# A change to a kernel

A Trainium2 kernel in raw Bass for eight cores. Each change is traced through the code before it is run; then its result is given, and at the end why.

## The inputs

From the reference program:

~~~python
kernel_name = 'mk_conv_attn_hybrid_d4_conv_nchw256_r2_7b7df3'
~~~

The reference program's inputs, by name, type and shape, before any split over the cores:

~~~text
x: float32 [4, 128, 32, 32]
L0_conv_w_qkv: float32 [384, 128]
L0_conv_b_qkv: float32 [384]
L1_conv_theta_w: float32 [64, 128]
L1_conv_theta_b: float32 [64]
L1_conv_phi_w: float32 [64, 128]
L1_conv_phi_b: float32 [64]
L1_conv_g_w: float32 [64, 128]
L1_conv_g_b: float32 [64]
L1_conv_W_w: float32 [128, 64]
L1_conv_W_b: float32 [128]
L1_conv_bn_gamma: float32 [128]
L1_conv_bn_beta: float32 [128]
L2_attn_w_qkv: float32 [128, 3072]
L2_attn_w_proj: float32 [1024, 128]
L2_attn_b_proj: float32 [128]
L2_ffn_router_w: float32 [8, 128]
L2_ffn_w1: float32 [8, 128, 128]
L2_ffn_b1: float32 [8, 128]
L2_ffn_w2: float32 [8, 128, 128]
L2_ffn_b2: float32 [8, 128]
L3_attn_W_in: float32 [584, 128]
L3_attn_conv_w: float32 [320, 4]
L3_attn_conv_b: float32 [320]
L3_attn_dt_bias: float32 [8]
L3_attn_A_log: float32 [8]
L3_attn_Dp: float32 [8]
L3_attn_gnorm_w: float32 [256]
L3_attn_norm_w: float32 [128]
L3_attn_W_out: float32 [128, 256]
L3_ffn_Wg: float32 [128, 8]
L3_ffn_bg: float32 [8]
L3_ffn_W1: float32 [8, 128, 512]
L3_ffn_b1: float32 [8, 512]
L3_ffn_W2: float32 [8, 512, 128]
L3_ffn_b2: float32 [8, 128]
~~~

## The kernel

This version passes the check below. Parts that the changes do not touch are left out, as marked.

~~~python
from contextlib import ExitStack
import concourse.bass as bass
from concourse import mybir
ALU = mybir.AluOpType
ACT = mybir.ActivationFunctionType
AX = mybir.AxisListType
F32 = mybir.dt.float32
BF16 = mybir.dt.bfloat16
F32R = mybir.dt.float32r
ds = bass.ds
CORES = 8
P = 128
B, C, HH, WW = 4, 128, 32, 32
N = HH * WW
T = B * N
TT = 512
NT = T // TT
# ... lines 18 to 26 left out
GROUPS = B * NB
# ... lines 28 to 57 left out
def build(nc, A, out):
    ctx = ExitStack()
    with ctx:
# ... lines 61 to 66 left out
        ps = ctx.enter_context(nc.psum_tensor("ps", [P, 8, 512], F32))
# ... lines 68 to 113 left out
        gst = sb("gst", [P, B, 2, 6], where=sA)
        gmv = sb("gmv", [P, B, 2], where=sA)
        gmean = sb("gmean", [P, B], where=sA)
        gdev = sb("gdev", [P, B], where=sA)
        gvar = sb("gvar", [P, B], where=sA)
        gstd = sb("gstd", [P, B], where=sA)
        grstd = sb("grstd", [P, B], where=sA)
# ... lines 121 to 133 left out
        th = sb("th", [P, B, HALF], where=sB)
        phi_low = sb("phi_low", [P, B * MK], where=sB)
        pgmax = sb("pgmax", [P, B * MK], where=sB)
        pg = sb("pg", [P, B * MK], where=sB)
        gT = sb("gT", [P, B * MK // P, P], where=sB)
# ... lines 139 to 143 left out
        WY = sb("WY", [P, B, 2, 2, HALF // 2], where=sB)
        bst = sb("bst", [P, NT, 6], where=sB)
# ... lines 146 to 254 left out
        after = sb_top("after", [P, P])
# ... lines 256 to 302 left out
        th_mm, th_out, pg_mm, pg_out, pg_ready, gT_mm, gT_out = (sem(n) for n in (
            "th_mm", "th_out", "pg_mm", "pg_out", "pg_ready", "gT_mm", "gT_out"))
        f_mm, f_max, f_exp, rsum1_ready, p1_norm, t1_mm = (sem(n) for n in (
            "f_mm", "f_max", "f_exp", "rsum1_ready", "p1_norm", "t1_mm"))
        d_phi = [sem(f"d_phi{b}") for b in range(B)]
# ... lines 308 to 339 left out
        FIRST, OTHERS = slice(0, 1), slice(1, B)
# ... lines 341 to 394 left out
        def pieces_at(n):
# ... lines 396 to 398 left out
            return now + [(b + 1, m) for m in ahead.get(i, ()) if b + 1 < B]
        def pad_at(n):
            b, i = divmod(n, NB)
            return b + 1 if b + 1 < B and i == (5 if b == 0 else 2) else None
        @block.sync
        def _(sp):
# ... lines 405 to 412 left out
            for b in range(1, B):
# ... lines 414 to 416 left out
            for b in range(B):
# ... lines 418 to 432 left out
        def _(pe):
            def stage1():
                wait_loaded(pe, 0)
                def group_means(k, images, step):
# ... lines 437 to 440 left out
                    else:
                        pe.matmul(ps[:, 6, B + images.start:B + images.stop], group4[:], gvar[:, images], start=True, stop=True)\
                          .then_inc(gst_mm, 1)
                def project(b, n):
                    bank = 6 + n % 2
                    kind, piece = PIECE_ORDER[n][0], int(PIECE_ORDER[n][1])
                    wait(pe, w3l_ready, 2 * (b - 1))
                    wait(pe, xpad_ready, 2 * b + (1 if kind == "q" else 2))
                    wait(pe, pj0_out, PIECES * b + n - 1)
                    if kind == "k":
                        mm = pe.matmul(ps[:, bank, 0:SIDE * WIN], w0[:, P:2 * P],
                                       xband[:, b % 2, 2 * piece, :, :].rearrange("p x y -> p (x y)"), start=True, stop=True)
                        if piece == KPIECES - 1:
                            mm = pe.matmul(ps[:, bank, SIDE * WIN:SIDE * (WIN + BS)].rearrange("p (x y) -> p x y", y=BS),
                                           w0[:, P:2 * P], xband[:, b % 2, NB - 1, :, BS:WIN], start=True, stop=True)
                    else:
                        for m in range(4):
                            mm = pe.matmul(ps[:, bank, m * P:(m + 1) * P].rearrange("p (x y) -> p x y", y=BS), w0[:, 0:P],
                                           xband[:, b % 2, 4 * piece + m, 2:2 + WW, 2:2 + BS], start=True, stop=True)
                    mm.then_inc(pj0_mm, 1)
# ... lines 461 to 469 left out
                def scores(n):
                    b, i = divmod(n, NB)
                    wait(pe, qm_ready, n + 1)
                    wait(pe, pj0_out, PIECES * b + NEEDED[i])
                    wait(pe, sub_done, n - 1)
                    pe.matmul(ps[:, n % 2, :], identb[:], wmask[:, (i > 0) + (i == NB - 1), :], start=True, stop=False)
                    for s, j in enumerate(ORDER):
                        for half in (slice(0, P // 2), slice(P // 2, P)):
                            mm = pe.matmul(ps[half, n % 2, s * KB:(s + 1) * KB].rearrange("p (x y) -> p x y", y=WIN),
                                           qm[half, n % 2, j, :, :].rearrange("p h q -> p (h q)"),
                                           k0[half, b % 2, BS * j:BS * j + WIN, BS * i:BS * i + WIN],
                                           start=False, stop=(s == NB - 1))
                    mm.then_inc(s0_ready, 1)
# ... lines 483 to 497 left out
                    mm.then_inc(v0_mm, 1)
                def weighted(n):
                    wait(pe, pt_out, n + 1)
                    wait(pe, v0_out, n + 1)
                    wait(pe, od_out, n)
                    for m in range(NB // 2):
                        for u in range(2):
                            keys = slice(u * KB, (u + 1) * KB)
                            mm = pe.matmul(ps[:, 4 + u, m * P:(m + 1) * P], vw[keys, n % 2, m, :], probT[keys, n % 2, m, :],
                                           start=True, stop=True)
                    mm.then_inc(pv0_done, 1)
                for step in range(2):
                    group_means(0, FIRST, step)
                for m in range(4):
                    project(0, m)
                pe.wait_ge(d_const, 16 * (len(W_CONST) + 1))
                pe.wait_ge(casts_ready, 2)
                for n in range(GROUPS + LAG0):
                    old = n - LAG0
                    if old >= 0:
                        transposes(old)
                        values(old)
                    if n in FOLD_AT:
                        fold(FOLD_AT.index(n))
                    if n in (3, 4):
                        group_means(1, OTHERS, n - 3)
                    if n < GROUPS:
                        for b, m in pieces_at(n):
                            project(b, m)
                        scores(n)
                    if old >= 0:
                        weighted(old)
                end_stage(pe, 0)
            def idle(n, bank):
                for m in range(n):
                    pe.matmul(ps[:, bank, :].rearrange("p (m q) -> p m q", q=P), identb[:], identb[:].unsqueeze(1).broadcast_to([P, 4, P]),
                              start=True, stop=True)
            def stage2(k):
                wait_loaded(pe, 1)
                def theta(b):
                    wait(pe, th_out, b - 1)
                    for hf in range(2):
                        mm = pe.matmul(ps[hf * CI:(hf + 1) * CI, b % 2, :], thw[:], X[:, b * N + hf * HALF:b * N + (hf + 1) * HALF],
                                       start=True, stop=True)
                    mm.then_inc(th_mm, 1)
                def project(s):
                    wait(pe, pg_out, s - 3)
                    pe.matmul(ps[:, 2 + s % 4, :], pgw[:], X[:, s * TT:(s + 1) * TT], start=True, stop=True).then_inc(pg_mm, 1)
                def outward_g(b):
                    wait(pe, pg_ready, b + 1)
                    wait(pe, gT_out, b - 1)
                    for m in range(MK // P):
                        mm = pe.matmul(ps[:, 6 + b % 2, m * P:(m + 1) * P], pg[CI:2 * CI, b * MK + m * P:b * MK + (m + 1) * P],
                                       ww[CI:2 * CI, :], start=True, stop=True)
                    mm.then_inc(gT_mm, 1)
                def scores(u):
                    b, part = divmod(u, 2)
                    wait(pe, f_exp, 4 * (u - 1))
                    if part == 0:
                        pe.wait_ge(d_phi[b], 16)
                    for i in range(2):
                        for hf, keys in enumerate((pg, phi_low)):
                            rows = slice(hf * CI, (hf + 1) * CI)
                            q = slice(part * 2 * P + i * P, part * 2 * P + (i + 1) * P)
                            mm = pe.matmul(ps[:, 2 * (u % 2) + hf, i * MK:(i + 1) * MK], th[rows, b, q],
                                           keys[rows, b * MK:(b + 1) * MK], start=True, stop=True)
                    mm.then_inc(f_mm, 1)
                def transposes(u):
                    wait(pe, p1_norm, u + 1)
                    wait(pe, p1_out[0], u)
                    wait(pe, p1_out[1], u)
                    for m in range(MK // P):
                        for t in range(4):
                            mm = pe.transpose(ps[:, 4 + m, t * P:(t + 1) * P], prob1[:, u % 2, t, m * P:(m + 1) * P], ident[:])
                        mm.then_inc(t1_mm, 1)
                def weighted(u):
                    wait(pe, p1_out[0], u + 1)
                    wait(pe, p1_out[1], u + 1)
                    wait(pe, wy_out, u - 1)
                    for m in range(MK // P):
# ... lines 578 to 593 stand in the diff
                        scores(u + 1)
                    if u >= 1:
                        weighted(u - 1)
                    if u < NT:
                        transposes(u)
                idle(20, 0)
                end_stage(pe, k)
            def norm(c, k, src, cols, rms=False, moe=None):
                base, back = NORM_TILES[c], NORM_BACK[c]
                tiles = TT // P
                spare = 4 if rms else 6
                one = len(cols) == 1
                if c == 0:
                    pe.wait_ge(centre_ready, 1)
                if moe:
                    wait_loaded(pe, MOE1 if moe is moe1 else MOE2)
                for i, x in enumerate(cols):
                    pe.matmul(ps[:, i, :], centre[:], src[:, x], start=True, stop=True).then_inc(mean_mm, 1)
                for i in range(len(cols)):
                    idle(3 if one else 1 - i, spare)
                    pe.wait_ge(sq_done, base + i + 1)
                    for m in range(tiles):
                        mm = pe.matmul(ps[:, 2 + i, m:m + 1], sq[:, i, m * P:(m + 1) * P], avg[:, 0:1], start=True, stop=True)
                    mm.then_inc(var_mm, 1)
                def spread(dst, inverses, i):
                    for m in range(tiles):
                        mm = pe.matmul(ps[:, dst, m * P:(m + 1) * P], inverses[:, i, m:m + 1].broadcast_to([P, P]), ident[:],
                                       start=True, stop=True)
                    return mm
                idle(3, spare)
                if rms:
                    for i in range(len(cols)):
                        pe.wait_ge(rms_ready, i + 1)
                        spread(6 + i, rmsr, i).then_inc(rms_mm, 1)
                for i in range(len(cols)):
                    if rms and i == 0:
                        continue
                    pe.wait_ge(rstd_ready, base + i + 1)
                    spread(4 + i, rstd, i).then_inc(rb_mm, 1)
                if moe:
                    for i, x in enumerate(cols):
                        pe.wait_ge(xn_done, NORM_OUT[c] + i + 1)
                        for m in range(tiles):
                            at = i * tiles + m
                            mm = pe.matmul(ps[:, 7, at * E:(at + 1) * E], XN[:, x.start + m * P:x.start + (m + 1) * P], moe.wg[:],
                                           start=True, stop=True)
                        mm.then_inc(lg_mm, 1)
                elif not rms:
                    idle(8, spare)
                    end_stage(pe, k)
            def stage3(k):
                pe.wait_ge(w3l_ready, 4)
                pe.wait_ge(casts_ready, 3)
                def make(n):
                    kind, what, bank = MADE[n]
                    wait(pe, pc_low, made_before(n))
                    if bank == 6:
                        wait(pe, xo_done, n >= MADE_INDEX["q", 11])
                    if kind == "q":
                        hf, g = divmod(what, H2)
                        part, x, at = g // 4, BOTH[hf], slice(g % 4 * P, (g % 4 + 1) * P)
                        mm = in_parts(pe, ps[:, bank, :], w3h[:, part, at], w3l[:, part, at], xh[:, x], xl[:, x])
                    else:
                        m, part = what
                        x = slice(m * P, (m + 1) * P)
                        mm = in_parts(pe, ps[:, bank, :], xh[:, x], xl[:, x], w3h[:, 2 + part, :], w3l[:, 2 + part, :])
                    mm.then_inc(pc_mm, 1)
                def scores(s):
                    hf, g, t = tile_of(s)
                    p = s // 4 % 2
                    wait(pe, pc_low, MADE_INDEX["q", s // 4] + 1)
                    wait(pe, ex_done, s - 3 if hf == 0 else s - 1)
                    keys = (t + 1) * P
                    qs = slice(s % 4 * P, (s % 4 + 1) * P)
                    for c in range(0, keys, TT):
                        w = min(TT, keys - c)
                        dst = ps[:, s % 4 if hf == 0 else 2 * (s % 2) + c // TT, 0:w]
                        last = c + w == keys
                        in_parts(pe, dst, qh[:, p, qs], ql[:, p, qs], xh[:, c:c + w], xl[:, c:c + w], stop=not last)
                        if last:
                            mm = pe.matmul(dst[:, w - P:w], identb[:], cmask[:], start=False, stop=True)
                    mm.then_inc(sc_mm, 1)
# ... lines 676 to 706 left out
                for s in range(TILES + PV_LAG):
                    if 0 <= s - TURN_LAG < TILES:
                        transposes(s - TURN_LAG)
                    if s < TILES:
                        scores(s)
# ... lines 712 to 996 left out
        def _(dve):
            link = Chain(dve, dve_chain)
            def stage1():
                def image_stats(k, b):
                    dve.wait_ge(d_x[k], 16 * (B - 1 if k else 1))
# ... lines 1002 to 1019 left out
                    x = X[:, b * N:(b + 1) * N].rearrange("p (i x y) -> p i x y", x=WW, y=BS)
                    band = xband[:, b % 2, :, 2:2 + WW, :]
                    for j, (dst, src) in enumerate(((band[:, :, :, 2:2 + BS], x), (band[:, 1:, :, 0:2], x[:, :-1, :, 2:BS]),
                                                    (band[:, :-1, :, 2 + BS:WIN], x[:, 1:, :, 0:2]))):
                        ins = dve.tensor_scalar(dst, src, gmean[:, b:b + 1], grstd[:, b:b + 1], ALU.subtract, ALU.mult)
                        if j != 1:
                            ins.then_inc(xpad_ready, 1)
                def own_heads(n):
                    wait(dve, od_out, n + 1)
                    wait(dve, x0_done, n - 1)
                    even, odd = (od[:, n % 2, h, :, :].rearrange("p s q -> p (s q)") for h in range(2))
                    link(dve.tensor_scalar(upd[:, n % 2, :], even, parity[:, 0:1], b0[:, 2:3], ALU.mult, ALU.add))
                    dve.scalar_tensor_tensor(upd[:, n % 2, :], odd, parity[:, 1:2], upd[:, n % 2, :], ALU.mult, ALU.add)\
                       .then_inc(upd_ready, 1)
                def below_max(n):
                    wait(dve, s0_ready, n + 1)
                    wait(dve, pt_mm, n - 3)
                    s = ps[:, n % 2, :].rearrange("p (j k) -> p j k", k=KB)
                    link(dve.tensor_reduce(max0[:, n % 2, :], s, AX.X, ALU.max))
                    dve.tensor_tensor(prob[:, n % 4, :, :], s, max0[:, n % 2, :].unsqueeze(2).broadcast_to([P, NB, KB]), ALU.subtract)\
                       .then_inc(sub_done, 1)
                def invert(n):
                    wait(dve, exp_done, n + 1)
                    wait(dve, norm0_done, n - 1)
                    link(dve.tensor_reduce(sum0[:, n % 2, :], prob[:, n % 4, :, :], AX.X, ALU.add))
                    dve.reciprocal(sum0[:, n % 2, :], sum0[:, n % 2, :]).then_inc(rsum0_ready, 1)
                image_stats(0, 0)
                for step in (group_sums, group_vars, group_stds):
                    step(0, FIRST)
                dve.wait_ge(fill_done, 2)
                pad(0)
                for n in range(GROUPS + LAG0 + 1):
                    if n >= LAG0 + 1:
                        own_heads(n - LAG0 - 1)
                    if n < GROUPS:
                        below_max(n)
                    if 1 <= n <= GROUPS:
                        invert(n - 1)
                    if n < B - 1:
                        image_stats(1, n + 1)
                    if n == 2:
                        group_sums(1, OTHERS)
                    if n == 3:
                        group_vars(1, OTHERS)
                    if n == 5:
                        group_stds(1, OTHERS)
                    if n < GROUPS and pad_at(n):
                        pad(pad_at(n))
                    if n in FOLD_AT:
                        for j in range(2):
                            k = 2 * FOLD_AT.index(n) + j
                            dve.wait_ge(w3h_ready, k + 1)
                            low(dve, w3l[:, k, :], ps[:, 6 + j, :], w3h[:, k, :]).then_inc(w3l_ready, 1)
                end_stage(dve, 0)
            def stage2(k):
                wait_loaded(dve, 1)
                dve.tensor_tensor(centre[:], ident[:], avg[:], ALU.subtract).then_inc(centre_ready, 1)
                def pool_keys(s):
                    dve.wait_ge(pg_mm, s + 1)
                    ins = dve.tensor_reduce(pgmax[:, s * P:(s + 1) * P].rearrange("p (w x) -> p w x", x=BS // 2),
                                            ps[:, 2 + s % 4, :].rearrange("p (w a x b) -> p w x a b", a=2, b=2, x=BS // 2),
                                            AX.XY, ALU.max)
                    link(ins)
                    dve.sem_inc(pg_out, 1)
                    if s % 2 == 1:
                        image = slice(s // 2 * MK, (s // 2 + 1) * MK)
                        dve.tensor_scalar(pg[:, image], pgmax[:, image], pgb[:], None, ALU.add).then_inc(pg_ready, 1)
                def maxima(s):
                    dve.wait_ge(f_mm, s + 1)
                    wait(dve, f_exp, 4 * (s - 1))
                    f = ps[:, 2 * (s % 2):2 * (s % 2) + 2, :].rearrange("p b (t k) -> p (b t) k", k=MK)
                    dve.tensor_reduce(negmax1[:, s % 2, :], f, AX.X, ALU.max, negate=True).then_inc(f_max, 1)
                def invert(s):
                    dve.wait_ge(f_exp, 4 * (s + 1))
                    wait(dve, p1_norm, s - 1)
                    dve.reciprocal(rsum1[:, s % 2, :], sum1[:, s % 2, :]).then_inc(rsum1_ready, 1)
                def copy_probT(s):
                    dve.wait_ge(t1_mm, 2 * s + 2)
                    wait(dve, wy_mm, s - 1)
                    dve.tensor_copy(prob1T[:, s % 2, 1, :], ps[:, 5, :]).then_inc(p1_out[1], 1)
# ... lines 1100 to 1108 stand in the diff
                    if n + 1 < NT:
                        maxima(n + 1)
                    if n < NT:
                        copy_probT(n)
                    if n >= 2:
                        ins = stats(n - 2)
                link(ins)
                dve.bn_aggr(bmv[:], bst[:].rearrange("p t s -> p (t s)")).then_inc(bn_ready, 1)
                dve.wait_ge(bstd_ready, 1)
                link(dve.reciprocal(bscale[:], bstd[:]))
                link(dve.tensor_tensor(bscale[:], bscale[:], bng[:, 0:1], ALU.mult))
                link(dve.tensor_tensor(bshift[:], bmv[:, 0:1], bscale[:], ALU.mult))
                dve.tensor_tensor(bshift[:], bng[:, 1:2], bshift[:], ALU.subtract).then_inc(bn_ready, 1)
                for i in range(NB):
                    dve.wait_ge(bn_out, i * P // TT + 1)
                    x = slice(i * P, (i + 1) * P)
                    hf, part, at = i // 4, i // 2 % 2, slice(i % 2 * P, (i % 2 + 1) * P)
                    blocks = "p (j x y) -> p j x y"
                    dve.tensor_tensor(XO[:, x].rearrange("p (y j x) -> p j x y", y=BS, x=BS),
                                            X[:, x].rearrange(blocks, y=BS, x=BS),
                                            WY[:, 0, part, hf, at].rearrange(blocks, y=BS, x=BS), ALU.add)
                end_stage(dve, k)
            def norm(c, k, src, cols, dst, rms=False, moe=None):
                base, back, done = NORM_TILES[c], NORM_BACK[c], NORM_OUT[c]
                if rms:
                    wait_loaded(dve, MAMBA)
                for i in range(len(cols)):
                    dve.wait_ge(sq_done, base + i + 1)
                    dve.tensor_copy(dev[:, i, :], ps[:, i, :])
                if rms:
                    for i in range(len(cols)):
                        dve.wait_ge(rms_std, i + 1)
                        dve.reciprocal(rmsr[:, i, :], nstd[:, i, :]).then_inc(rms_ready, 1)
                    dve.wait_ge(std_done, base + 2)
                    link(dve.reciprocal(rstd[:, 1, :], nown[:]))
                    dve.sem_inc(rstd_ready, 2)
                    for i, x in enumerate(cols):
                        dve.wait_ge(rms_mm, i + 1)
                        dve.scalar_tensor_tensor(dst[:, x], dev[:, i, :], nw[:], ps[:, 6 + i, :], ALU.mult, ALU.mult).then_inc(xr_ready, 1)
                    body = slice(TAPS - 1, TAPS - 1 + HALF)
                    for i, x in enumerate(cols):
                        dve.wait_ge(xrh_done, i + 1)
                        low(dve, xrl[:, i, body], dst[:, x], xrh[:, i, body]).then_inc(xrl_done, 1)
                    dve.wait_ge(xrl_done, 1)
                    dve.tensor_scalar(xrl[:, 1, 0:TAPS - 1], xrl[:, 0, HALF:].bitcast(F32), side[:, 0:1], None, ALU.mult)\
                       .then_inc(xrl_done, 1)
                    dve.wait_ge(rb_mm, back + 1)
                    dve.tensor_tensor(XN[:, HALF:N], dev[:, 1, :], ps[:, 5, :], ALU.mult).then_inc(xr_ready, 1)
                else:
                    for i in range(len(cols)):
                        dve.wait_ge(std_done, base + i + 1)
                        dve.reciprocal(rstd[:, i, :], nstd[:, i, :]).then_inc(rstd_ready, 1)
                    if moe:
                        dve.memset(moe.rows[:, :, PARTS * E:], 0.0)
                    for i, x in enumerate(cols):
                        dve.wait_ge(rb_mm, back + i + 1)
                        dve.tensor_tensor(dst[:, x], dev[:, i, :], ps[:, 4 + i, :], ALU.mult).then_inc(xn_done, 1)
                    for i, x in enumerate(cols[0:1] if moe else cols):
                        dve.wait_ge(xh_done, done + i + 1)
                        ins = low(dve, xl[:, x], dst[:, x], xh[:, x])
                        if moe:
                            ins.then_inc(xl_done, 1)
                if not moe and not rms:
                    end_stage(dve, k)
            def stage3(k):
                wait_loaded(dve, 2)
                def low_piece(n):
                    kind, what, bank = MADE[n]
                    wait(dve, pc_out, n + 1)
                    if kind == "q":
                        ins = dve.scalar_tensor_tensor(ql[:, what % 2, :], ps[:, bank, :], SCALE, qh[:, what % 2, :].bitcast(F32),
                                                       ALU.mult, ALU.subtract)
                    else:
                        m, part = what
                        half = slice(part * TT, (part + 1) * TT)
                        ins = low(dve, vl[:, m, half], ps[:, bank, :], vh[:, m, half])
                    ins.then_inc(pc_low, 1)
                def maxima(s):
                    wait(dve, sc_mm, s + 1)
                    hf, g, t = tile_of(s)
# ... lines 1189 to 1437 left out
        def _(act):
            def stage1():
# ... lines 1440 to 1442 left out
                def deviations(k, images):
                    act.wait_ge(gst_mm, 2 * k + 2)
                    act.activation(gstd[:, images], ps[:, 6, B + images.start:B + images.stop], ACT.Sqrt, bias=eps5[:])\
# ... lines 1446 to 1457 left out
                            ins = act.activation(k0[:, b % 2, :, WW:SIDE],
                                                 ps[:, bank, SIDE * WIN:SIDE * (WIN + BS)].rearrange("p (x y) -> p x y", y=BS),
                                                 ACT.Identity, bias=b0[:, 1:2])
                    else:
                        ins = act.activation(q0[:, b % 2, piece * TT:(piece + 1) * TT], ps[:, bank, :], ACT.Identity, bias=b0[:, 0:1])
                    ins.then_inc(pj0_out, 1)
                def copy_probT(n):
                    wait(act, pt_mm, n + 1)
                    wait(act, pv0_done, n - 1)
                    act.activation(probT[:, n % 2, :, :].rearrange("p m q -> p (m q)"), ps[:, 2, :], ACT.Copy).then_inc(pt_out, 1)
                def exps(n):
                    wait(act, sub_done, n + 1)
                    pr = prob[:, n % 4, :, :].rearrange("p j k -> p (j k)")
                    act.activation(pr, pr, ACT.Exp).then_inc(exp_done, 1)
                def copy_values(n):
                    wait(act, v0_mm, n + 1)
                    wait(act, pv0_done, n - 1)
                    act.activation(vw[:, n % 2, :, :].rearrange("p m c -> p (m c)"), ps[:, 3, :], ACT.Copy).then_inc(v0_out, 1)
                def copy_own(n):
                    wait(act, pv0_done, n + 1)
                    wait(act, upd_ready, n - 1)
                    for k in range(P // 32):
                        r = slice(32 * k, 32 * (k + 1))
                        own = ps[r, 4:6, :].rearrange("p u (m c) -> p (u m) c", c=P)[:, :, r].rearrange("p s (h q) -> p s h q", q=QB)
                        ins = act.activation(od[r, n % 2, :, :, :].rearrange("p h s q -> p s h q"), own, ACT.Copy)
                    ins.then_inc(od_out, 1)
                deviations(0, FIRST)
                act.activation(warm[:, 1:2], eps5[:], ACT.Exp)
                act.wait_ge(d_const, 16 * (len(W_CONST) + 1))
                act.activation(identb[:], ident[:], ACT.Copy).then_inc(casts_ready, 1)
                act.activation(wmask[:], wmaskf[:], ACT.Copy).then_inc(casts_ready, 1)
                for m in range(4):
                    copy_piece(0, m)
                for n in range(GROUPS + LAG0 + 1):
                    if n >= LAG0 + 1:
                        copy_own(n - LAG0 - 1)
                    if LAG0 <= n < GROUPS + LAG0:
                        copy_probT(n - LAG0)
                        copy_values(n - LAG0)
                    if n < GROUPS:
                        for b, m in pieces_at(n):
                            copy_piece(b, m)
                    if 1 <= n <= GROUPS:
                        exps(n - 1)
                    if n == 4:
                        deviations(1, OTHERS)
                    if n in FOLD_AT:
                        for j in range(2):
                            k = 2 * FOLD_AT.index(n) + j
                            act.wait_ge(w3_mm, k + 1)
                            act.activation(w3h[:, k, :], ps[:, 6 + j, :], ACT.Copy).then_inc(w3h_ready, 1)
                    if n == FOLD_AT[0]:
                        wait_loaded(act, 2)
                        act.activation(cmask[:], cmaskf[:], ACT.Copy).then_inc(casts_ready, 1)
                end_stage(act, 0)
            def early_sqrt():
                act.activation(warm[:, 0:1], eps5[:], ACT.Sqrt)
            def stage2(k):
                wait_loaded(act, 1)
                def copy_theta(b):
                    act.wait_ge(th_mm, b + 1)
                    act.activation(th[:, b, :], ps[:, b % 2, :], ACT.Identity, bias=thb[:]).then_inc(th_out, 1)
                def copy_gT(b):
                    act.wait_ge(gT_mm, b + 1)
                    act.activation(gT[:, 2 * b:2 * b + 2, :].rearrange("p m c -> p (m c)"), ps[:, 6 + b % 2, 0:2 * P], ACT.Copy)\
                       .then_inc(gT_out, 1)
                def exps(s):
                    act.wait_ge(f_max, s + 1)
                    wait(act, t1_mm, 2 * (s - 1))
                    wait(act, p1_norm, s - 1)
                    for t in range(4):
                        act.activation(prob1[:, s % 2, t, :], ps[:, 2 * (s % 2) + t // 2, t % 2 * MK:(t % 2 + 1) * MK], ACT.Exp,
                                       bias=negmax1[:, s % 2, t:t + 1], accum_out=sum1[:, s % 2, t:t + 1]).then_inc(f_exp, 1)
                def copy_probT(s):
                    act.wait_ge(t1_mm, 2 * s + 1)
                    wait(act, wy_mm, s - 1)
                    act.activation(prob1T[:, s % 2, 0, :], ps[:, 4, :], ACT.Copy).then_inc(p1_out[0], 1)
                def copy_wy(u):
                    act.wait_ge(wy_mm, u + 1)
                    act.activation(WY[:, u // 2, u % 2, :, :].rearrange("p a q -> p (a q)"), ps[:, 6 + u % 2, :], ACT.Identity, bias=wb[:])\
# ... lines 1538 to 1546 stand in the diff
                        exps(n + 1)
                    if n >= 1:
                        copy_wy(n - 1)
                    if n < NT:
                        copy_probT(n)
                act.wait_ge(bn_ready, 1)
                act.activation(bstd[:], bmv[:, 1:2], ACT.Sqrt, bias=eps5[:]).then_inc(bstd_ready, 1)
                act.wait_ge(bn_ready, 2)
                for hf in range(2):
                    wy = WY[:, 0, :, hf, :]
                    act.activation(wy, wy, ACT.Identity, bias=bshift[:], scale=bscale[:]).then_inc(bn_out, 1)
                end_stage(act, k)
            def norm(c, k, src, cols, rms=False, moe=None):
                base, done = NORM_TILES[c], NORM_OUT[c]
                for i in range(len(cols)):
                    act.wait_ge(mean_mm, base + i + 1)
                    act.activation(sq[:, i, :], ps[:, i, :], ACT.Square).then_inc(sq_done, 1)
                for i in range(len(cols)):
                    act.wait_ge(var_mm, base + i + 1)
                    var = ps[:, 2 + i, 0:TT // P]
                    if rms:
                        act.activation(nstd[:, i, :], var, ACT.Sqrt, bias=rmsbias[:], scale=1.0 + RMS_EPS).then_inc(rms_std, 1)
                        if i == 0:
                            act.sem_inc(std_done, 1)
                        else:
                            act.activation(nown[:], var, ACT.Sqrt, bias=eps5[:]).then_inc(std_done, 1)
                    else:
                        act.activation(nstd[:, i, :], var, ACT.Sqrt, bias=eps5[:]).then_inc(std_done, 1)
                if rms:
                    act.activation(ea[:], alog[:], ACT.Exp)
                    high_weights2(0, 2)
                    for i, x in enumerate(cols):
                        act.wait_ge(xr_ready, i + 1)
                        act.activation(xrh[:, i, TAPS - 1:], xr[:, x], ACT.Copy).then_inc(xrh_done, 1)
                    act.wait_ge(xrh_done, 1)
                    act.activation(xrh[:, 1, 0:TAPS - 1], xrh[:, 0, HALF:].bitcast(F32), ACT.Identity, scale=side[:, 0:1])\
                       .then_inc(xrh_done, 1)
                else:
                    act.activation(warm[:, 1:2], eps5[:], ACT.Exp)
                    for i, x in enumerate(cols):
                        act.wait_ge(xn_done, done + i + 1)
                        act.activation(xh[:, x], XN[:, x], ACT.Copy).then_inc(xh_done, 1)
                    if not moe:
                        end_stage(act, k)
            def high_weights1():
                m = moe1
                wait_loaded(act, MOE1)
                for es in (slice(0, 4), slice(4, E)):
                    act.activation(m.w1h[:, es, :], m.w1[:, es, :], ACT.Copy).then_inc(wh_out, 1)
                    act.activation(m.w2h[:, es, :], m.w2[:, es, :], ACT.Copy).then_inc(wh_out, 1)
                early_sqrt()
            def high_weights2(first, last):
                m = moe2
                if first == 0:
                    wait_loaded(act, MOE2)
                for n in range(first, last):
                    e, j = divmod(n, 2)
                    w, h = ((m.w1, m.w1h), (m.w2, m.w2h))[j]
                    act.activation(h[:, e, :], w[:, e, :], ACT.Copy).then_inc(wh_out, 1)
            def high_conv_weights():
                act.wait_ge(wk_ready, 1)
                act.activation(wkh[:], wk[:], ACT.Copy).then_inc(wkh_ready, 1)
                act.activation(wzh[:], wz[:], ACT.Copy).then_inc(wkh_ready, 1)
                for r in range(2):
                    act.activation(woutg[:, r, :], wout[:, r, :], ACT.Copy, scale=gnw[:, r:r + 1])
            def stage3(k):
                def copy_piece(n):
                    kind, what, bank = MADE[n]
                    wait(act, pc_mm, n + 1)
                    if kind == "q":
                        wait(act, sc_mm, 4 * (what - 1))
                        ins = act.activation(qh[:, what % 2, :], ps[:, bank, :], ACT.Copy, scale=SCALE)
                    else:
                        m, part = what
                        ins = act.activation(vh[:, m, part * TT:(part + 1) * TT], ps[:, bank, :], ACT.Copy)
                    ins.then_inc(pc_out, 1)
                def exps(s):
                    hf, g, t = tile_of(s)
                    wait(act, mx_done, s + 1)
                    if s >= 4:
# ... lines 1627 to 1780 left out
        def _(pool):
# ... lines 1782 to 1813 left out
            def stage2(k):
# ... lines 1815 to 1817 left out
                for u in range(NT):
# ... lines 1819 to 1909 left out
def kernel(**inputs):
# ... lines 1911 to 1972 left out
    x = f("x").reshape(B, C, NB, BS, NB, BS).transpose(0, 1, 2, 4, 5, 3).reshape(B, C, N)
    own = []
    for core in range(CORES):
        image, half = divmod(core, 2)
        order = [image] + [b for b in range(B) if b != image]
# ... lines 1978 to 1987 left out
    halves = np.stack([r.results[core]["out"] for core in range(CORES)]).reshape(B, 2, C, HALF)
    return np.ascontiguousarray(halves.transpose(0, 2, 1, 3)).reshape(B, C, HH, WW)
~~~

## The check

Each version is built for the chip and then run in the instruction-level simulator with its race detector on. The run must end, and the outputs must be finite and agree with the reference within bounds. A version can fail by a data race, a semaphore race, a deadlock, NaN or inf, wrong values, a read of memory that it has not written, or a refusal by the build. The simulator fills memory that was never written with NaN and refuses most reads of bytes that still belong to an earlier tile.

## Change 1, to the kernel above

~~~diff
--- before.py
+++ after.py
@@ -578,16 +578,20 @@
                         mm = pe.matmul(ps[:, 6 + u % 2, :], gT[:, u // 2 * 2 + m, :], prob1T[:, u % 2, m, :],
                                        start=(m == 0), stop=(m == 1))
                     mm.then_inc(wy_mm, 1)
-                for b in range(B):
+                for b in range(B - 1):
                     theta(b)
                     project(2 * b)
                     project(2 * b + 1)
                     if b >= 1:
                         outward_g(b - 1)
+                theta(B - 1)
                 pe.wait_ge(th_out, B)
+                scores(0)
+                outward_g(B - 2)
+                project(NT - 2)
+                project(NT - 1)
+                outward_g(B - 1)
                 pe.wait_ge(pg_out, NT)
-                scores(0)
-                outward_g(B - 1)
                 pe.wait_ge(gT_out, B)
                 for u in range(NT + 1):
                     if u + 1 < NT:
@@ -1100,9 +1104,11 @@
                 def stats(s):
                     dve.wait_ge(wy_out, s + 1)
                     return dve.bn_stats(bst[:, s, :], WY[:, s // 2, s % 2, :, :])
-                for s in range(NT):
+                for s in range(NT - 2):
                     pool_keys(s)
                 maxima(0)
+                pool_keys(NT - 2)
+                pool_keys(NT - 1)
                 for n in range(NT + 2):
                     if n < NT:
                         invert(n)
@@ -1538,9 +1544,10 @@
                        .then_inc(wy_out, 1)
                 for b in range(B):
                     copy_theta(b)
-                    if b >= 1:
+                    if 1 <= b < B - 1:
                         copy_gT(b - 1)
                 exps(0)
+                copy_gT(B - 2)
                 copy_gT(B - 1)
                 for n in range(NT + 1):
                     if n + 1 < NT:
~~~

### Trace

1. Hunks.
 - Hunk 1 (PE): the opening loop runs b = 0..2. Then come theta(3), the wait th_out ≥ 4, scores(0), outward_g(2), project(6), project(7), outward_g(3), the wait pg_out ≥ 8 and the wait gT_out ≥ 4. It touches banks 0–7, th_mm, pg_mm, gT_mm and f_mm.
 - Hunk 2 (DVE): pool_keys(0..5), then maxima(0), then pool_keys(6) and pool_keys(7). It touches banks 0–5, pgmax, pg, negmax1, pg_out, pg_ready and f_max.
 - Hunk 3 (ACT): copy_gT(0) and copy_gT(1) stay in the loop. exps(0) now precedes copy_gT(2) and copy_gT(3). It touches banks 0, 1, 6, 7, gT, prob1, sum1, f_exp and gT_out.

2. Sizes. T = 4·1024 and TT = 512, so NT = 8. Project slots are banks 2 + s % 4: s = 0..7 gives 2,3,4,5,2,3,4,5. theta uses banks 0,1,0,1. outward_g uses 6,7,6,7. scores(0) uses 2·0+hf, which is 0 and 1. scores(1) uses 2 and 3. transposes use 4 and 5, weighted 6 and 7. Every call still happens exactly once and in the same relative order within its own kind: project 0..7, outward_g 0..3, pool_keys 0..7, copy_gT 0..3. So each counter keeps its meaning.

3. PE, first trips. b=0: theta(0) has no effective wait, then project(0) and project(1). b=1: theta(1); project(2), whose wait is pg_out ≥ -1; project(3), ≥ 0; then outward_g(0) waits pg_ready ≥ 1. b=2: theta(2) waits th_out ≥ 1; project(4) waits pg_out ≥ 1, which frees bank 2; project(5) waits ≥ 2, which frees bank 3; outward_g(1) waits pg_ready ≥ 2. Then theta(3) waits th_out ≥ 2, which frees bank 1 from theta(1). Nothing here changed.

4. Does scores(0) overwrite a theta result that is still being read? `pe.wait_ge(th_out, B)` stands in front of it, and copy_theta(3) is the fourth increment of th_out. All reads of banks 0 and 1 by ACT are complete by then, and th is written for every image. Closed by that wait.

5. Are the keys of scores(0) ready? It reads pg[0:CI, 0:MK] and phi_low for image 0. PE has already waited pg_ready ≥ 1 in outward_g(0), and pg_ready 1 is pool_keys(1)'s `.then_inc(pg_ready, 1)` on the write of image 0. phi_low is covered by `pe.wait_ge(d_phi[b], 16)` with b = 0. The DVE writes other columns of pg later (image 3, from pool_keys(7)), disjoint from 0:MK. PE's first read of image 3's keys is scores(6), after outward_g(3)'s wait of pg_ready ≥ 4.

6. Can d_phi[0] arrive before pool_keys(7)? This matters, since pool_keys(6) and (7) now stand behind maxima(0), which needs scores(0), which needs d_phi[0]. If the SP transfer for image 0 waited for all of pg, a cycle would close. The SP loop is `for b in range(B):` with its body left out. The semaphores are one per image (`d_phi = [sem(f"d_phi{b}") ...]`) and pg_ready counts per image. The printed lines show per-image handoff and no whole-tensor wait; the body itself cannot be confirmed. Only images 0 to 2 can be ready before maxima(0), and scores(0) asks only for image 0.

7. Deadlock walk, DVE. pool_keys(5) needs pg_mm ≥ 6, given by project(5) at b=2, ahead of scores(0). pg_ready then stands at 3. maxima(0) needs f_mm ≥ 1 from scores(0); its `wait(dve, f_exp, -4)` is vacuous. pool_keys(6) needs pg_mm ≥ 7 from project(6).

8. Deadlock walk, PE after scores(0). outward_g(2) needs pg_ready ≥ 3, already given by pool_keys(5), and gT_out ≥ 1 from copy_gT(0). project(6) needs pg_out ≥ 3, project(7) needs ≥ 4: both past. outward_g(3) needs pg_ready ≥ 4, which is pool_keys(7), behind maxima(0) and project(7), both issued earlier. Its gT_out ≥ 2 comes from copy_gT(1), which ACT runs at b=2. No edge points backwards.

9. Deadlock walk, ACT. b=0: copy_theta(0). b=1: copy_theta(1), copy_gT(0). b=2: copy_theta(2), copy_gT(1), which needs gT_mm ≥ 2 from outward_g(1), issued before theta(3). b=3: copy_theta(3), and the condition `1 <= b < B - 1` is false. exps(0) needs f_max ≥ 1 from maxima(0). copy_gT(2) and copy_gT(3) follow. PE's `gT_out` ≥ 4 wait comes after outward_g(3), so ACT can always reach it. Copies number 1+1+2 = 4, matching B.

10. Do two engines meet in one bank? The PSUM page of the Trainium skill says any two engines on the same bank and quadrant collide, reads against reads too. Banks 0 and 1: PE scores(0), then DVE maxima(0) after f_mm, then ACT exps(0) after f_max. The next PE write is scores(2), which waits f_exp ≥ 4. Bank 4: project(6) after pool_keys(2) (pg_out ≥ 3); bank 5: project(7) after pool_keys(3). Bank 6: outward_g(2) after copy_gT(0); bank 7: outward_g(3) after copy_gT(1). Each pair is ordered by a wait.

11. The moved wait `pe.wait_ge(pg_out, NT)` used to precede scores(0). Which later writes need it? scores(1) writes banks 2 and 3, last read by pool_keys(4) and (5); transposes(0) writes 4 and 5, last read by pool_keys(6) and (7). Both come after the wait in its new place. scores(0) itself touches neither. weighted(0) writes bank 6 after gT_out ≥ 4, so gT is complete too.

12. DVE neighbours. maxima(0) writes only negmax1[:, 0], read by exps(0) after f_max. The following pool_keys(6) writes pgmax columns of its own and has no dependency on maxima(0). pool_keys(7) adds pgb over image 3 after `link(ins)` on both reductions. The Chain helper is built in issue order, so its count follows the new order. invert(0) needs f_exp ≥ 4, from exps(0).

13. ACT neighbours. exps(0) writes prob1[:, 0] and sum1[:, 0], reads banks 0 and 1, and its t1_mm and p1_norm waits are vacuous at s = 0. copy_gT then writes gT, separate from those. All are named tensors, and ACT has passed the stage entry and already written th there. The allocation lines for prob1 are left out, but nothing printed places it over pg or gT.

14. Weighing. No operand or instruction form changed, so the build has nothing new to refuse. The values computed are the same, with only the order altered. The one place resting on an unseen line is the SP wait behind d_phi[0]; a whole-tensor wait there would mean a deadlock. The riskiest new access is scores(0) writing banks 0 and 1 before the last projections, closed by `pe.wait_ge(th_out, B)` in front and `pe.wait_ge(d_phi[b], 16)` inside. The forecast is that the version passes.

Verdict before the run: it passes the check (chance of passing: 92 in 100).

### Result

The version passed the check. It also gave the right result on a Trainium2 chip.

## Why change 1 passed

A near version failed with a data race:

~~~text
PsumBankConflict: PSUM bank conflict (core 0): PE WRITE(ps) and the earlier Activation READ(ps) both use PSUM bank 0, partitions 0-31, and nothing orders them: the earlier instruction is Activation instruction #267 and engine PE is only synchronized with Activation instructions through #265.
Prior Instruction I-6534 : ACT Activation wait:S[th_mm]>=3 out=[dt.float32@th_set+1024:[[2048, 128], [1, 512]]] in=[dt.float32@ps_set:[[4096, 128], [1, 512]], dt.float32@thb_set:[[1, 128], [1, 1]], 1, 0] func=ActivationFunctionType.Identity  update:S[th_out]++1
[cut]
~~~

From that version to this one:

~~~diff
--- before.py
+++ after.py
@@ -586,5 +586,5 @@
                         outward_g(b - 1)
                 theta(B - 1)
-                pe.wait_ge(pg_out, NT - 2)
+                pe.wait_ge(th_out, B)
                 scores(0)
                 outward_g(B - 2)
@@ -592,5 +592,4 @@
                 project(NT - 1)
                 outward_g(B - 1)
-                pe.wait_ge(th_out, B)
                 pe.wait_ge(pg_out, NT)
                 pe.wait_ge(gT_out, B)
~~~

The easiest break is bank 0. `theta(b)` writes bank `b % 2`, so bank 0 is last filled by theta(2) and read by copy_theta(2); bank 1 is last read by copy_theta(3). `scores(0)` then writes banks 0 and 1. Without a th_out wait in front of `scores(0)`, the strongest PE wait on the theta copies is theta(3)'s `wait(pe, th_out, b - 1)`, th_out ≥ 2, which covers copy_theta(0) and copy_theta(1) but neither copy_theta(2) nor copy_theta(3). `pe.wait_ge(th_out, B)` directly before `scores(0)` covers all four.

The near version had `pe.wait_ge(pg_out, NT - 2)` there and the th_out wait after `outward_g(B - 1)`. pg_out counts DVE work and orders no ACT read. The message names an Activation that waits `S[th_mm]>=3` and updates th_out: copy_theta(2). In ACT's order copy_theta(1), copy_gT(0), copy_theta(2), #267 puts #265 at copy_theta(1), exactly what th_out ≥ 2 gives. The writing PE instruction is not printed, but in the code scores(0) holds the only PE writes of bank 0 between theta(2) and the near version's late th_out wait.

The rule, one bank and quadrant not shared by two engines without order, is in the PSUM page and the message. Moving `pe.wait_ge(pg_out, NT)` later is safe: scores(0) uses neither banks 2 to 5 nor image 3's keys, and the wait still precedes scores(1) and transposes(0).

The trace in hindsight. The forecast was right. Step 4 decided it: it names `pe.wait_ge(th_out, B)` in front of scores(0) as what frees banks 0 and 1, and the near version's message confirms that need. Step 11 settled the moved pg_out wait. Step 6 rested on the left-out SP body behind d_phi[0]; the pass shows that no deadlock arises there. Step 12's claim about Chain's count and step 13's about the placement of prob1 also rested on left-out lines; the pass found no fault in either.

To carry over. When a matmul is hoisted above projections and its waits are shuffled, find the last reader of each PSUM bank it writes and check that a wait on that reader's own engine still stands before it; a count from another engine does not serve unless that engine had waited for the reader, directly or through a further engine.
